# A change to a kernel

A Trainium2 kernel in raw Bass. Each change is traced through the code before it is run; then its result is given, and at the end why.

## The inputs

From the reference program:

~~~python
kernel_name = 'mk_decoder_preln_d4_seqx_r8_3807d6'
~~~

The reference program's inputs, by name, type and shape:

~~~text
x: float32 [16, 128, 128]
ctx_1024: float32 [16, 128, 128]
mask_1xSxS2_if1: int32 [1, 128, 128]
L0_attn_W_qkv: float32 [384, 128]
L0_attn_W_out: float32 [128, 128]
L0_ffn_W_exp: float32 [128, 512]
L0_ffn_b_exp: float32 [512]
L0_ffn_up_weights: float32 [9, 256, 2, 2]
L0_ffn_up_bias: float32 [512]
L0_ffn_down_weights: float32 [9, 256, 2, 2]
L0_ffn_W_con: float32 [512, 128]
L0_ffn_b_con: float32 [128]
L0_ffn_down_bias: float32 [128]
L1_attn_W_el: float32 [128, 24]
L1_attn_b_el: float32 [24]
L1_attn_W_le: float32 [24, 128]
L1_attn_b_le: float32 [128]
L1_xattn_Wq: float32 [128, 128]
L1_xattn_bq: float32 [128]
L1_xattn_Wk: float32 [128, 128]
L1_xattn_bk: float32 [128]
L1_xattn_Wv: float32 [128, 128]
L1_xattn_bv: float32 [128]
L1_xattn_Wo: float32 [128, 128]
L1_xattn_bo: float32 [128]
L1_ffn_Wg: float32 [128, 8]
L1_ffn_bg: float32 [8]
L1_ffn_We: float32 [8, 128, 128]
L1_ffn_be: float32 [8, 128]
L2_attn_Wq: float32 [128, 128]
L2_attn_Wk: float32 [128, 128]
L2_attn_Wv: float32 [128, 128]
L2_attn_Wr: float32 [128, 128]
L2_attn_u_bias: float32 [16, 8]
L2_attn_v_bias: float32 [16, 8]
L2_xattn_Wq: float32 [128, 128]
L2_xattn_Wk: float32 [128, 128]
L2_xattn_Wv: float32 [128, 128]
L2_ffn_W_qkv: float32 [128, 384]
L2_ffn_b_qkv: float32 [384]
L2_ffn_W_gate: float32 [128, 8]
L2_ffn_b_gate: float32 [8]
L2_ffn_W_experts: float32 [8, 128, 128]
L2_ffn_b_experts: float32 [8, 128]
L3_attn_w_qkv: float32 [384, 128]
L3_attn_b_qkv: float32 [384]
L3_attn_w_out: float32 [128, 128]
L3_attn_b_out: float32 [128]
L3_xattn_Wq: float32 [128, 128]
L3_xattn_bq: float32 [128]
L3_xattn_Wk: float32 [128, 128]
L3_xattn_bk: float32 [128]
L3_xattn_Wv: float32 [128, 128]
L3_xattn_bv: float32 [128]
L3_ffn_W_router: float32 [128, 8]
L3_ffn_b_router: float32 [8]
L3_ffn_W1: float32 [8, 128, 512]
L3_ffn_b1: float32 [8, 512]
L3_ffn_W2: float32 [8, 512, 128]
L3_ffn_b2: float32 [8, 128]
~~~

## The kernel

This version passes the check below. Parts that the changes do not touch are left out, as marked.

~~~python
from contextlib import ExitStack
import numpy as np
import concourse.bass as bass
from concourse import mybir
F32 = mybir.dt.float32
BF16 = mybir.dt.bfloat16
I32 = mybir.dt.int32
U32 = mybir.dt.uint32
ALU = mybir.AluOpType
ACT = mybir.ActivationFunctionType
AX = mybir.AxisListType.X
BATCH, SEQ, DIM = 16, 128, 128
# ... lines 13 to 18 stand in the diff
HIDDEN0 = 512
STAGES0 = 9
EXPERTS = 8
FF3 = 512
CODE, DATA = 24, 12
EPS_LN = 1e-5
MASKED = -float(2 ** 100)
CLIP = 1.0 - 1e-7
SCALES = (2, 4, 8, 16, 32)
LN_SHIFT = 2.0 ** 30
LANE_RANGE = range(LANES)
EXP_LN, TANH_ARCTAN = "natural_log_exp_and_others", "sigmoid_and_others"
ORDER_FIRST = {"tensor": "", "vector": "", "scalar": "", "gpsimd": ""}
ORDER_OTHERS = {"tensor": "", "vector": "", "scalar": "", "gpsimd": "", "sync": ""}
class Seen:
    def __init__(self):
        self.count = {}
    def next(self, sem, step=1):
        self.count[sem.num] = self.count.get(sem.num, 0) + step
        return self.count[sem.num]
def interleave(order, programs):
    for lane in order:
        next(programs[int(lane)])
    for program in programs:
        for _ in program:
            pass
def decoder_program(nc, dram, cols, out):
    with ExitStack() as whole:
        stored = whole.enter_context(nc.semaphore("stored"))
# ... lines 48 to 52 left out
        def lane_sems(name):
            return [sem(f"{name}{u}") for u in LANE_RANGE]
        def sb(name, shape, dt=F32, scope=whole):
            return scope.enter_context(nc.sbuf_tensor(name, shape, dt))
        loaded = sem("loaded")
        loaded_later = sem("loaded_later")
        x_kept = lane_sems("x_kept")
        dve_step, act_step, pool_step = sem("dve_step"), sem("act_step"), sem("pool_step")
# ... lines 61 to 64 left out
        x_in = lane_sems("x_in")
# ... lines 66 to 68 left out
        xn_ready = lane_sems("xn_ready")
# ... lines 70 to 80 left out
        right_ready = lane_sems("right_ready")
# ... lines 82 to 86 left out
        bd_ready = lane_sems("bd_ready")
        bd_out = [[sem(f"bd_out{u}_{c}") for c in range(4)] for u in LANE_RANGE]
        bd_back = [[sem(f"bd_back{u}_{c}") for c in range(4)] for u in LANE_RANGE]
# ... lines 90 to 108 left out
        h_psum = lane_sems("h_psum")
        h_ready = lane_sems("h_ready")
        h_odd_ready = lane_sems("h_odd_ready")
        y_taken = lane_sems("y_taken")
        logs_ready = lane_sems("logs_ready")
# ... lines 114 to 117 left out
        x_all = sb("x_all", [SEQ, BATCH * DIM])
        ctx_all = sb("ctx_all", [SEQ, BATCH * DIM])
# ... lines 120 to 130 left out
        bigA = [whole.enter_context(nc.psum_tensor(f"bigA{u}", [128, 1024], F32)) for u in LANE_RANGE]
        bankB = [whole.enter_context(nc.psum_tensor(f"bankB{u}", [128, 512], F32)) for u in LANE_RANGE]
        bankC = [whole.enter_context(nc.psum_tensor(f"bankC{u}", [128, 512], F32)) for u in LANE_RANGE]
# ... lines 134 to 156 left out
        with ExitStack() as scope, nc.Block() as block:
# ... lines 158 to 169 left out
            def _(sp):
                sp.dma_start(pack["first"][:, :], dram["first"]).then_inc(loaded, 16)
                sp.dma_start(rows[:, :], dram["butterfly"]).then_inc(loaded, 16)
                sp.dma_start(mask_raw[:, :], dram["mask"]).then_inc(loaded_later, 16)
                sp.dma_start(x_all[:, :].rearrange("s (b d) -> s b d", b=BATCH),
                             dram["x"].rearrange("b s d -> s b d")).then_inc(loaded_later, 16)
                sp.dma_start(ctx_all[:, :].rearrange("s (b d) -> s b d", b=BATCH),
                             dram["ctx"].rearrange("b s d -> s b d")).then_inc(loaded_later, 16)
                sp.dma_start(pack["later"][:, :], dram["later"]).then_inc(loaded_later, 16)
                sp.wait_ge(loaded_later, 64)
            @block.tensor
            def _(pe):
                seen = Seen()
# ... lines 183 to 205 left out
            def _(dve):
                seen = Seen()
                def link(ins):
                    ins.then_inc(dve_step, 1)
                    dve.wait_ge(dve_step, seen.next(dve_step))
# ... lines 211 to 248 left out
            def _(pool):
                seen = Seen()
                pool.wait_ge(loaded, 32)
                for s in range(STAGES0):
# ... lines 253 to 263 left out
                    pool.wait_ge(pool_step, seen.next(pool_step))
                    last = nc.gpsimd.tensor_tensor(brow[(s + 1) % 2][:, :], brow_t[:, :], brow_s[:, :], ALU.add)
                    last.then_inc(pool_step, 1)
                    pool.wait_ge(pool_step, seen.next(pool_step))
                nc.gpsimd.tensor_copy(brow_t[:, :], brow[STAGES0 % 2][:, :]).then_inc(prep_row, 1)
        end_of_turn()
        def lane_sb(name, shape, dt=F32):
            return [sb(f"{name}{u}", shape, dt) for u in LANE_RANGE]
# ... lines 272 to 274 left out
        ctx = lane_sb("ctx", [SEQ, DIM])
# ... lines 276 to 280 left out
        kX = lane_sb("kX", [DIM, HEADS * SEQ])
        sx = lane_sb("sx", [SEQ, HEADS * SEQ])
        pT = lane_sb("pT", [SEQ, HEADS * SEQ])
        zrel = lane_sb("zrel", [SEQ, HEADS * (SEQ + 1)])
        v32 = lane_sb("v32", [SEQ, HEADS, VPAD])
        oT = lane_sb("oT", [128, 512])
        att = lane_sb("att", [SEQ, DIM])
        attT = lane_sb("attT", [DIM, SEQ])
        stats = lane_sb("stats", [SEQ, 6])
        mv = lane_sb("mv", [SEQ, 2])
        rs = lane_sb("rs", [SEQ, 8])
        nmax = lane_sb("nmax", [SEQ, HEADS])
        hs = lane_sb("hs", [SEQ, 4 * HEADS])
        gate = lane_sb("gate", [SEQ, 64])
        gidx = lane_sb("gidx", [SEQ, 8], U32)
        gT = lane_sb("gT", [32, SEQ])
        golay = lane_sb("golay", [SEQ, DATA * CODE])
        dshift = pT
        def chained(engine, step_sem, seen):
            def link(ins):
# ... lines 301 to 306 stand in the diff
            return t.rearrange("p (h k) -> p h k", h=n)
        def result_bank(u):
            return bigA[u][:, 0:DIM]
        class TensorStages:
            def __init__(self, pe):
                self.pe, self.seen = pe, Seen()
            def wait(self, s):
                self.pe.wait_ge(s, self.seen.next(s))
            def context_transpose(self, u):
                self.wait(x_in[u])
                nc.tensor.transpose(bankC[u][:, 0:128], ctx[u][:, :], ident).then_inc(ctxT_psum[u], 1)
            def norm_transpose(self, u):
                self.wait(xn_ready[u])
                nc.tensor.transpose(bankB[u][:, 0:128], xn[u][:, :], ident).then_inc(xnT_psum[u], 1)
            def normed(self, u):
                self.wait(xnT_ready[u])
            def project_rope(self, u):
                self.normed(u)
                nc.tensor.matmul(bigA[u][:, 0:512], xnT[u][:, :], field("L0_attn_WqksT"), start=True, stop=True)
                nc.tensor.matmul(bigA[u][:, 512:640], xnT[u][:, :], field("L0_attn_WvT"),
# ... lines 327 to 339 left out
            def position_scores(self, u, c):
# ... lines 341 to 345 left out
                else:
                    self.wait(bd_ready[u])
# ... lines 348 to 351 left out
            def scores(self, u, q, mask=None, kind=""):
                if kind == "relative":
                    if q < 2:
                        self.wait(bd_ready[u])
# ... lines 356 to 363 left out
                if q == 0:
                    self.seen.next(right_ready[u])
# ... lines 366 to 382 left out
            def weighted_values(self, u, t, direct=False):
                if t == 0 and direct:
                    self.wait(v_ready[u])
                    self.seen.next(scores_taken[u], 2)
# ... lines 387 to 401 left out
            def attention(self, u, mask=None, kind=""):
                yield self.scores(u, 0, mask, kind)
                yield self.scores(u, 1, mask, kind)
                yield self.transpose_probs(u, 0)
                yield self.scores(u, 2, mask, kind)
                yield self.transpose_probs(u, 1)
                yield self.scores(u, 3, mask, kind)
                yield self.transpose_probs(u, 2)
                yield self.weighted_values(u, 0)
                yield self.transpose_probs(u, 3)
                yield self.weighted_values(u, 1)
                yield self.weighted_values(u, 2)
                yield self.weighted_values(u, 3)
                yield self.values_transpose(u)
                self.wait(att_ready[u])
            def output_transpose(self, u):
                nc.tensor.transpose(bankB[u][:, 0:128], att[u][:, :], ident).then_inc(attT_psum[u], 1)
# ... lines 419 to 426 left out
            def butterfly_hidden(self, u):
# ... lines 428 to 431 left out
                last.then_inc(h_psum[u], 1)
# ... lines 433 to 465 left out
            def linear_experts(self, u, weight, b):
                nc.tensor.matmul(bigA[u][:, b * 512:b * 512 + 512], xnT[u][:, :], quarter(field(weight), b),
                                 start=True, stop=True).then_inc(h_psum[u], 1)
            def mlp_hidden(self, u, e):
# ... lines 470 to 473 left out
                last.then_inc(h_psum[u], 1)
            def mlp_out(self, u, e):
                self.wait(h_odd_ready[u] if e % 2 else h_ready[u])
                if e == 1:
                    self.wait(y_taken[u])
                    self.wait(y_taken[u])
                elif e >= 3:
                    self.wait(y_taken[u])
# ... lines 482 to 487 left out
            def single_scores(self, u):
                self.wait(left_ready[u])
                self.wait(right_ready[u])
                nc.tensor.matmul(result_bank(u), left[u][:, :], right[u][:, :], start=True, stop=True)\
                    .then_inc(scores_psum[u], 1)
            def single_transpose(self, u):
                self.seen.next(scores_taken[u])
# ... lines 495 to 505 left out
            def rope_attention(self, u):
                yield self.norm_transpose(u)
                yield self.project_rope(u)
                yield self.rows_transpose(u)
                yield from self.attention(u, causal_bf)
                yield self.output_transpose(u)
                yield self.output_product(u, "L0_attn_WoT")
            def retention(self, u):
                yield self.decay(u)
                self.seen.next(xn_ready[u])
            def butterfly_mlp(self, u):
                yield self.norm_transpose(u)
                yield self.butterfly_hidden(u)
                yield self.butterfly_out(u)
# ... lines 520 to 526 left out
            def masked_attention(self, u):
# ... lines 528 to 532 left out
                yield from self.attention(u, maskadd_bf)
                yield self.output_transpose(u)
                yield self.output_product(u, "L1_xattn_WoT")
            def linear_mixture(self, u):
# ... lines 537 to 543 left out
                self.seen.next(y_taken[u])
            def relative_attention(self, u):
# ... lines 546 to 551 left out
                yield from self.attention(u, None, "relative")
            def relu_attention(self, u):
# ... lines 554 to 557 left out
                yield from self.attention(u)
            def mixture_and_attention(self, u):
# ... lines 560 to 564 left out
                yield from self.attention(u)
# ... lines 566 to 569 left out
                self.seen.next(y_taken[u])
# ... lines 571 to 579 left out
                self.wait(att_ready[u])
                yield self.output_transpose(u)
                yield self.output_product(u, "L3_attn_w_outT")
            def single_attention(self, u):
                yield self.project_kv(u, "L3_xattn", ctxT)
                yield self.norm_transpose(u)
                self.normed(u)
                yield self.project_q(u, "L3_xattn")
                yield self.single_scores(u)
                yield self.single_transpose(u)
                yield self.single_values(u)
            def mlp_mixture(self, u):
                yield self.norm_transpose(u)
                self.normed(u)
                yield self.router(u, "L3_ffn_W_router", bankC)
                yield self.mlp_hidden(u, 0)
                yield self.mlp_hidden(u, 1)
                for e in range(EXPERTS):
                    if e == 1:
                        yield self.gate_transpose(u)
                        yield self.gate_bias(u, "L3_ffn_b2")
# ... lines 601 to 606 stand in the diff
            def __init__(self, dve):
                self.dve, self.seen = dve, Seen()
            def after(self, ins):
                ins.then_inc(dve_step, 1)
                count = self.seen.next(dve_step)
                yield
                self.dve.wait_ge(dve_step, count)
            def wait(self, s):
                self.dve.wait_ge(s, self.seen.next(s))
            def norm_stats(self, u):
                yield from self.after(nc.vector.bn_stats(stats[u][:, :], x[u][:, :]))
                nc.vector.bn_aggr(mv[u][:, :], stats[u][:, :]).then_inc(var_ready[u], 1)
                yield
                self.wait(var_ready[u])
                yield from self.after(nc.vector.tensor_scalar(rs[u][:, 0:1], mv[u][:, 1:2], EPS_LN, None, ALU.add))
            def norm_apply(self, u):
                self.wait(rstd_ready[u])
                v, r, t = (rs[u][:, i:i + 1] for i in (0, 1, 2))
                yield from self.after(nc.vector.scalar_tensor_tensor(out=t, in0=r, scalar=v, in1=r, op0=ALU.mult, op1=ALU.mult))
                nc.vector.tensor_scalar(xn[u][:, :], x[u][:, :], mv[u][:, 0:1], r, ALU.subtract, ALU.mult)
                yield from self.after(nc.vector.tensor_scalar(t, t, -0.5, 1.5, ALU.mult, ALU.add))
                nc.vector.tensor_scalar(xn[u][:, :], xn[u][:, :], t, None, ALU.mult).then_inc(xn_ready[u], 1)
                yield
# ... lines 630 to 635 stand in the diff
                nc.vector.tensor_tensor(tok[u][:, 0:256], bigA[u][:, 0:256], field("rope_cos"), ALU.mult)
                yield from self.after(nc.vector.tensor_tensor(tok[u][:, 256:512], bigA[u][:, 256:512], field("rope_sin"), ALU.mult))
                nc.vector.tensor_tensor(tok[u][:, 0:256], tok[u][:, 0:256], tok[u][:, 256:512], ALU.add)\
                    .then_inc(qk_ready[u], 1)
                yield
            def heads_of(self, t):
                return t.rearrange("p (h d) -> p h d", h=HEADS)
            def take_right(self, u, source, name, kind):
                src = source[:, 0:128]
                spread, own = over_heads(src, 4), per_head(head_mask[:, 0:4])
                first = by_head(quarter(kX[u], 0), 4)
                if kind == "bias":
                    bias = field(name + "_bk")
                    nc.vector.tensor_scalar(right[u][:, :], src, bias, None, ALU.add).then_inc(right_ready[u], 1)
                    if name == "L3_xattn":
                        return
                    last = nc.vector.scalar_tensor_tensor(out=first, in0=spread, scalar=bias, in1=own,
                                                          op0=ALU.add, op1=ALU.mult)
                elif kind == "relu":
                    nc.vector.tensor_scalar(right[u][:, :], src, 0.0, None, ALU.max).then_inc(right_ready[u], 1)
                    last = nc.vector.scalar_tensor_tensor(out=first, in0=spread, scalar=0.0, in1=own,
                                                          op0=ALU.max, op1=ALU.mult)
                else:
                    nc.vector.tensor_copy(right[u][:, :], src).then_inc(right_ready[u], 1)
# ... lines 660 to 671 left out
                elif kind == "relu":
                    last = nc.vector.tensor_scalar(vo, vh, 0.0, None, ALU.max)
                else:
                    last = nc.vector.tensor_copy(vo, vh)
                last.then_inc(v_ready[u], 1)
            def take_transposed(self, u, source):
                self.wait(qkT_psum[u])
                self.take_right(u, source[u], "", "")
            def position_scores(self, u, c):
                z = by_head(zrel[u][:, :], HEADS)
                if c == 0:
                    yield from self.after(nc.vector.memset(z[:, :, 0:1], 0.0))
                self.wait(bd_low[u])
                high = bankC[u][:, :] if c % 2 else bigA[u][:, 512:1024]
                nc.vector.copy_predicated(z[:, 4 * c:4 * c + 4, 1:SEQ + 1], over_heads(sel_int, 4), by_head(high, 4))\
                    .then_inc(bd_ready[u], 1)
                yield
            def scores_max(self, u, q, relative=False):
                self.wait(scores_psum[u])
                heads = slice(4 * q, 4 * q + 4)
# ... lines 692 to 698 stand in the diff
                yield
            def normalise(self, u):
                self.wait(o_psum[u])
                o = bigA[u][:, 512:1024].rearrange("p (h d) -> p h d", h=HEADS)
                r = hs[u][:, 0:HEADS]
                yield from self.after(nc.vector.reciprocal(r[:, :, None], o[:, :, HDIM:HDIM + 1]))
                ins = nc.vector.tensor_tensor(self.heads_of(att[u][:, :]), o[:, :, 0:HDIM], per_head(r, HDIM), ALU.mult)
                ins.then_inc(att_ready[u], 1)
                yield
                self.wait(att_ready[u])
            def attention(self, u, relative=False):
                for q in range(4):
                    yield from self.scores_max(u, q, relative)
            def add_attention(self, u):
                yield from self.after(nc.vector.tensor_tensor(x[u][:, :], x[u][:, :], att[u][:, :], ALU.add))
            def add_bias(self, u, bias):
                yield from self.after(nc.vector.tensor_tensor(x[u][:, :], x[u][:, :], bias, ALU.add))
            def add_result(self, u):
                self.wait(y_psum[u])
                yield from self.after(nc.vector.tensor_tensor(x[u][:, :], x[u][:, :], result_bank(u), ALU.add))
            def add_gated_bias(self, u):
                self.wait(y_psum[u])
                nc.vector.tensor_tensor(x[u][:, :], x[u][:, :], bankB[u][:, 128:256], ALU.add).then_inc(y_taken[u], 1)
                self.wait(y_taken[u])
            def retain(self, u):
                self.wait(y_psum[u])
                yield from self.after(nc.vector.tensor_tensor(att[u][:, :], xn[u][:, :], result_bank(u), ALU.mult))
                yield from self.after(nc.vector.tensor_tensor(x[u][:, :], x[u][:, :], att[u][:, :], ALU.add))
            def square_context(self, u):
                nc.vector.tensor_tensor(tok[u][:, 0:128], ctx[u][:, :], ctx[u][:, :], ALU.mult)\
# ... lines 729 to 774 left out
            def add_linear_experts(self, u, b):
                self.wait(h_psum[u])
# ... lines 777 to 780 left out
            def mlp_hidden(self, u, e):
                self.wait(h_psum[u])
# ... lines 783 to 788 left out
            def mlp_out(self, u, e):
                self.wait(y_psum[u])
                bank = bankB[u] if e % 2 else bankC[u]
                nc.vector.scalar_tensor_tensor(
                    out=x[u][:, :], in0=bank[:, 128:256], scalar=gate[u][:, e:e + 1],
                    in1=x[u][:, :], op0=ALU.mult, op1=ALU.add).then_inc(y_taken[u], 1)
                self.wait(y_taken[u])
# ... lines 796 to 824 left out
            def log_difference(self, u):
                self.dve.wait_ge(logs_ready[u], self.seen.next(logs_ready[u], 2))
                nc.vector.tensor_tensor(pT[u][:, HALF:], pT[u][:, HALF:], sx[u][:, HALF:], ALU.subtract)\
                    .then_inc(logs_diff_high[u], 1)
# ... lines 829 to 841 left out
            def manifold_normalise(self, u):
# ... lines 843 to 850 left out
                nc.vector.tensor_tensor(self.heads_of(att[u][:, :]), o[:, :, 0:HDIM], per_head(t, HDIM), ALU.mult)\
                    .then_inc(att_ready[u], 1)
                self.seen.next(att_ready[u])
# ... lines 854 to 864 left out
                                                         in1=x[u][:, :], op0=ALU.mult, op1=ALU.add))
                yield
            def finished(self, u):
                nc.vector.tensor_copy(att[u][:, :], x[u][:, :]).then_inc(x_done[u], 1)
            def rope_attention(self, u):
                yield from self.norm_stats(u)
                yield from self.norm_apply(u)
                self.seen.next(xn_ready[u])
                yield from self.rope(u)
                yield self.take_transposed(u, bankC)
                yield from self.attention(u)
                yield from self.normalise(u)
                yield from self.add_result(u)
            def retention(self, u):
                yield self.square_context(u)
                self.seen.next(small_ready[u])
                yield from self.norm_stats(u)
                yield from self.norm_apply(u)
                self.wait(xn_ready[u])
                yield from self.retain(u)
# ... lines 885 to 890 stand in the diff
                yield from self.norm_stats(u)
                yield from self.norm_apply(u)
                yield from self.add_bias(u, field("L1_attn_b_le"))
                yield from self.code_bits(u)
                yield from self.add_result(u)
            def masked_attention(self, u):
                yield from self.norm_stats(u)
                yield self.take_kv(u, "bias", "L1_xattn")
                yield from self.norm_apply(u)
                yield from self.add_bias(u, field("L1_xattn_bo"))
                yield from self.attention(u)
                yield from self.normalise(u)
                yield from self.add_result(u)
            def linear_mixture(self, u):
                yield from self.norm_stats(u)
                yield from self.norm_apply(u)
                yield from self.gates_start(u, "L1_ffn_bg", bankC)
                yield from self.gates_finish(u, True)
                yield from self.add_linear_experts(u, 0)
                yield from self.add_linear_experts(u, 1)
                yield self.add_gated_bias(u)
            def relative_attention(self, u):
# ... lines 913 to 917 left out
                yield from self.attention(u, True)
                yield from self.normalise(u)
                yield from self.add_attention(u)
            def relu_attention(self, u):
# ... lines 922 to 924 left out
                yield from self.attention(u)
                yield from self.normalise(u)
                yield from self.add_attention(u)
            def mixture_and_attention(self, u):
# ... lines 929 to 933 left out
                yield from self.attention(u)
# ... lines 935 to 939 left out
            def geodesic_attention(self, u):
# ... lines 941 to 948 left out
                yield self.log_difference(u)
# ... lines 950 to 959 left out
            def mlp_mixture(self, u):
# ... lines 961 to 963 left out
                for e in range(EXPERTS):
                    if e % 2 == 0:
                        self.seen.next(h_psum[u])
# ... lines 967 to 972 left out
        class ScalarStages:
            def __init__(self, act):
                self.act, self.seen = act, Seen()
                self.link = chained(act, act_step, self.seen)
            def wait(self, s):
                self.act.wait_ge(s, self.seen.next(s))
# ... lines 979 to 1028 left out
                bank = bankC[u] if q % 2 else bankB[u]
                nc.scalar.copy(quarter(pT[u], q), bank[:, :]).then_inc(pT_ready[u], 1)
            def take_values(self, u):
                self.wait(oT_psum[u])
                nc.scalar.copy(oT[u][:, :], bigA[u][:, 0:512]).then_inc(oT_ready[u], 1)
            def attention(self, u, relative=False):
                yield self.exponentials(u, 0, relative)
                yield self.exponentials(u, 1, relative)
                yield self.take_probs(u, 0)
                yield self.exponentials(u, 2, relative)
                yield self.take_probs(u, 1)
                yield self.exponentials(u, 3, relative)
                yield self.take_probs(u, 2)
                yield self.take_probs(u, 3)
                yield self.take_values(u)
            def take_attT(self, u):
                self.wait(attT_psum[u])
                nc.scalar.copy(attT[u][:, :], bankB[u][:, 0:128]).then_inc(attT_ready[u], 1)
            def gelu(self, u):
                self.wait(h_psum[u])
                for c in range(4):
# ... lines 1050 to 1055 stand in the diff
                self.wait(smallT_psum[u])
                nc.scalar.copy(gT[u][0:n, :], bankB[u][0:n, 0:128]).then_inc(smallT_ready[u], 1)
            def gates(self, u):
                self.wait(gate_max[u])
                nc.scalar.activation(gate[u][:, 48:56], gate[u][:, 8:16], ACT.Exp, bias=gate[u][:, 24:25])\
                    .then_inc(gate_exp[u], 1)
            def mlp_hidden(self, u, e):
                self.wait(h_psum[u])
                for c in range(4):
                    i = e * 4 + c
                    last = nc.scalar.activation(kX[u][:, c * 128:c * 128 + 128], bigA[u][:, c * 128:c * 128 + 128],
                                                ACT.Relu, bias=field("L3_ffn_b1")[:, i:i + 1])
                last.then_inc(h_ready[u], 1)
            def unit_norms(self, u):
                self.wait(var_ready[u])
                n2, r = hs[u][:, 0:2 * HEADS], hs[u][:, 2 * HEADS:4 * HEADS]
                self.link(nc.scalar.activation(r, n2, ACT.Ln, scale=LN_SHIFT))
                nc.scalar.activation(r, r, ACT.Exp, scale=-0.5).then_inc(rstd_ready[u], 1)
            def cosine_logs(self, u, half):
                self.wait(scores_taken[u])
                self.wait(scores_taken[u])
# ... lines 1077 to 1079 left out
                nc.scalar.activation(c, c, ACT.Ln, scale=1.0, bias=field("ones")).then_inc(logs_ready[u], 1)
            def angles(self, u):
                load_tables(TANH_ARCTAN)
# ... lines 1083 to 1087 left out
                load_tables(EXP_LN)
# ... lines 1089 to 1096 left out
            def rope_attention(self, u):
                yield from self.norm(u)
                yield self.rope_values(u)
                yield self.take_transposed(u, bankB, HSCALE)
                yield from self.attention(u)
                yield self.take_attT(u)
            def retention(self, u):
                yield self.rstd(u)
            def butterfly_mlp(self, u):
                yield from self.norm(u)
                yield self.gelu(u)
# ... lines 1108 to 1112 left out
            def masked_attention(self, u):
                yield from self.norm(u)
                yield self.take_q(u, "L1_xattn")
                yield from self.attention(u)
# ... lines 1117 to 1122 left out
            def relative_attention(self, u):
# ... lines 1124 to 1127 left out
                yield from self.attention(u, True)
            def relu_attention(self, u):
                yield from self.norm(u)
                yield self.take_q(u, "L2_xattn")
                yield from self.attention(u)
            def mixture_and_attention(self, u):
# ... lines 1134 to 1136 left out
                yield from self.attention(u)
# ... lines 1138 to 1141 left out
                yield self.unit_norms(u)
                yield self.take_transposed(u, bankC, 1.0)
                yield self.cosine_logs(u, 0)
                yield self.cosine_logs(u, 1)
                yield self.angles(u)
                yield self.kernel_values(u, 0)
                yield self.kernel_values(u, 1)
                yield self.take_values(u)
                yield self.take_attT(u)
            def single_attention(self, u):
                yield from self.norm(u)
                yield self.take_q(u, "L3_xattn")
                yield self.single_exp(u)
                yield self.take_attT(u)
            def mlp_mixture(self, u):
                yield from self.norm(u)
                yield self.gates(u)
                yield self.mlp_hidden(u, 0)
                for e in range(2, EXPERTS, 2):
                    self.seen.next(h_psum[u])
# ... lines 1162 to 1167 stand in the diff
            nc.scalar.preload_act_table_set(name)
        class PoolStages:
            def __init__(self, pool):
# ... lines 1171 to 1181 stand in the diff
                nc.gpsimd.tensor_tensor(by_head(quarter(kX[u], q), 4), over_heads(right[u], 4),
                                        per_head(head_mask[:, 4 * q:4 * q + 4]), ALU.mult).then_inc(expanded[u], 1)
            def attention(self, u):
                for q in range(1, 4):
                    yield self.expand(u, q)
            def log_difference(self, u):
# ... lines 1188 to 1203 stand in the diff
            yield from s.relative_attention(u)
            yield from s.relu_attention(u)
            yield from s.mixture_and_attention(u)
            yield from s.geodesic_attention(u)
# ... lines 1208 to 1222 stand in the diff
                    t = TensorStages(pe)
                    interleave(ORDER_FIRST["tensor"], [first_layer(t, u) for u in LANE_RANGE])
# ... lines 1225 to 1232 stand in the diff
                    load_tables(EXP_LN)
                    a = ScalarStages(act)
                    interleave(ORDER_FIRST["scalar"], [first_layer(a, u) for u in LANE_RANGE])
            end_of_turn()
        with ExitStack() as scope:
            all_stats = sb("all_stats", [SEQ, BATCH * 6], F32, scope)
            all_mv = sb("all_mv", [SEQ, BATCH * 2], F32, scope)
            all_r = sb("all_r", [SEQ, 4 * BATCH], F32, scope)
            xh = sx[0]
            head_row = sx[1]
            sn, above = kX[0], kX[1]
            ext = sb("ext", [SEQ, 2], F32, scope)
            sc = sb("sc", [1, 32], F32, scope)
            fr = sb("fr", [DIM, 16], F32, scope)
            scaled = sb("scaled", [DIM, DIM], F32, scope)
            block = scope.enter_context(nc.Block())
            mvv = all_mv[:, :].rearrange("p (b t) -> p b t", t=2)
            var, r0, rt, rr = (all_r[:, i * BATCH:(i + 1) * BATCH] for i in range(4))
            n_first = SCALES[-1] ** 2
            @block.sync
            def _(sp):
                sp.wait_ge(xn_ready[0], 1)
                sp.dma_start(head_row[0:1, 0:n_first], xh[0:n_first // DIM, 0:DIM]).then_inc(loaded, 16)
                sp.wait_ge(loaded, 16)
            @block.vector
            def _(dve):
                seen = Seen()
                link = chained(dve, dve_step, seen)
                for b in range(BATCH):
                    last = nc.vector.bn_stats(all_stats[:, b * 6:b * 6 + 6], x_all[:, b * DIM:b * DIM + DIM])
                link(last)
                for b in range(BATCH):
# ... lines 1265 to 1272 left out
                xv, xo = (t[:, :].rearrange("p (b d) -> p b d", b=BATCH) for t in (x_all, xh))
                link(nc.vector.tensor_tensor(xo, xv, mvv[:, :, 0:1].to_broadcast([SEQ, BATCH, DIM]), ALU.subtract))
                nc.vector.tensor_tensor(xo, xo, per_head(rr, DIM), ALU.mult).then_inc(xn_ready[0], 1)
                dve.wait_ge(xn_ready[0], 1)
# ... lines 1277 to 1330 left out
            def _(act):
                link = chained(act, act_step, Seen())
                load_tables(EXP_LN)
                act.wait_ge(var_ready[0], 1)
                link(nc.scalar.activation(rt, var, ACT.Ln))
                nc.scalar.activation(r0, rt, ACT.Exp, scale=-0.5).then_inc(rstd_ready[0], 1)
                act.wait_ge(small_ready[1], 1)
                nc.scalar.activation(sc[0:1, 13:18], sc[0:1, 8:13], ACT.Ln).then_inc(smallT_ready[1], 1)
                act.wait_ge(small_ready[0], 2)
                nc.scalar.activation(fr[:, 8:9], fr[:, 6:7], ACT.Sin)
                nc.scalar.activation(fr[:, 9:10], fr[:, 7:8], ACT.Sin).then_inc(smallT_ready[0], 1)
            @block.tensor
            def _(pe):
                pe.wait_ge(small_ready[0], 1)
                nc.tensor.transpose(bankB[0][0:1, 0:128], ext[:, 0:1], ident)
                nc.tensor.transpose(bankB[0][0:1, 128:256], ext[:, 1:2], ident).then_inc(smallT_psum[0], 1)
                pe.wait_ge(att_ready[0], 1)
                nc.tensor.matmul(bankC[0][:, 0:1], field("ones_row"), sc[0:1, 25:26], start=True, stop=True)\
                    .then_inc(y_psum[0], 1)
                pe.wait_ge(qk_ready[0], 1)
# ... lines 1351 to 1390 stand in the diff
                    interleave(ORDER_OTHERS["tensor"], [other_layers(t, u) for u in LANE_RANGE])
# ... lines 1392 to 1399 stand in the diff
                    load_tables(EXP_LN)
                    a = ScalarStages(act)
                    interleave(ORDER_OTHERS["scalar"], [other_layers(a, u) for u in LANE_RANGE])
            end_of_turn()
        with nc.Block() as block:
            @block.sync
            def _(sp):
                sp.wait_ge(stored, 16 * BATCH)
def rope_tables():
    freq = 1.0 / 10000.0 ** (np.arange(0, HDIM, 2, dtype=np.float32) / HDIM)
    angle = np.outer(np.arange(SEQ, dtype=np.float32), freq.astype(np.float32))
    emb = np.concatenate([angle, angle], -1).astype(np.float32)
    sign = np.where(np.arange(HDIM) < HDIM // 2, -1.0, 1.0)
    cos, sin = np.cos(emb), np.sin(emb) * sign
    return np.tile(cos, (1, 2 * HEADS)), np.tile(sin, (1, 2 * HEADS))
def position_table():
    freq = (1.0 / 10000.0 ** (np.arange(0, DIM, 2, dtype=np.float32) / DIM)).astype(np.float32)
    pos = np.arange(-(SEQ - 1), SEQ, dtype=np.float32)
    angle = (pos[:, None] * freq[None, :]).astype(np.float32)
    emb = np.zeros((2 * SEQ - 1, DIM), np.float32)
# ... lines 1420 to 1504 left out
def side_by_side(fields):
    where, at = {}, 0
    for name, a in fields.items():
        where[name] = (at, a.shape[1], a.shape[0])
        at += a.shape[1]
    packed = np.zeros((128, at), np.float32)
# ... lines 1511 to 1522 left out
def kernel(**inputs):
# ... lines 1524 to 1528 left out
    arrays = {
# ... lines 1530 to 1532 left out
        "x": np.ascontiguousarray(w["x"]), "ctx": np.ascontiguousarray(w["ctx_1024"]),
# ... lines 1534 to 1537 left out
    dram["shift"] = [nc.dram_tensor(f"shift_{u}", (HEADS, SEQ * (SEQ + 1)), F32, kind="Internal").ap()
                     for u in LANE_RANGE]
    out = nc.dram_tensor("out_0", (BATCH, SEQ, DIM), F32, kind="ExternalOutput").ap()
# ... lines 1541 to 1543 left out
~~~

## The check

Each version is built for the chip and then run in the instruction-level simulator with its race detector on. The run must end, and the outputs must be finite and agree with the reference within bounds. A version can fail by a data race, a semaphore race, a deadlock, NaN or inf, wrong values, a read of memory that it has not written, or a refusal by the build. The simulator fills memory that was never written with NaN and refuses most reads of bytes that still belong to an earlier tile.

## Change 1, to the kernel above

~~~diff
--- before.py
+++ after.py
@@ -13,6 +13,8 @@
 HEADS = 16
 HDIM = DIM // HEADS
 LANES = 2
+ROUNDS = 2
+TURNS = BATCH // (LANES * ROUNDS)
 HALF = HEADS // 2 * SEQ
 QUARTER = HALF // 2
 VPAD = 32
@@ -301,6 +303,8 @@
                 ins.then_inc(step_sem, 1)
                 engine.wait_ge(step_sem, seen.next(step_sem))
             return link
+        def batch_columns(turn, u, i):
+            return bass.ds(turn * (LANES * ROUNDS * DIM) + (i * LANES + u) * DIM, DIM)
         def quarter(t, q):
             return t[:, q * QUARTER:(q + 1) * QUARTER]
         def by_head(t, n):
@@ -601,6 +605,9 @@
                     yield self.mlp_out(u, e)
                     if e + 2 < EXPERTS:
                         yield self.mlp_hidden(u, e + 2)
+                self.seen.next(y_taken[u], 2)
+            def start(self, u):
+                yield
             def finished(self, u):
                 pass
         class VectorStages:
@@ -630,6 +637,7 @@
             def start(self, u):
                 nc.vector.memset(v32[u][:, :, HDIM + 1:VPAD], 0.0)
                 nc.vector.memset(v32[u][:, :, HDIM:HDIM + 1], 1.0)
+                yield
                 self.wait(x_in[u])
             def rope(self, u):
                 self.wait(proj_psum[u])
@@ -692,7 +700,7 @@
                 s = by_head(bigA[u][:, (q % 2) * 512:(q % 2) * 512 + 512], 4)
                 if relative:
                     o = by_head(quarter(sx[u], q), 4)
-                    self.dve.wait_ge(bd_back[u][q], 16)
+                    self.dve.wait_ge(bd_back[u][q], self.seen.next(bd_back[u][q], 16))
                     yield from self.after(nc.vector.tensor_tensor(o, s, by_head(quarter(dshift[u], q), 4), ALU.add))
                     s = o
                 nc.vector.tensor_reduce(nmax[u][:, heads], s, AX, ALU.max, negate=True).then_inc(max_ready[u], 1)
@@ -885,6 +893,7 @@
             def butterfly_mlp(self, u):
                 yield from self.norm_stats(u)
                 yield from self.norm_apply(u)
+                self.seen.next(xn_ready[u])
                 yield from self.add_bias(u, down_bias[:, :])
                 yield from self.add_result(u)
             def filter_and_code(self, u):
@@ -1050,6 +1059,7 @@
                     last = nc.scalar.activation(kX[u][:, c * 128:c * 128 + 128], bigA[u][:, 512 + c * 128:640 + c * 128],
                                                 ACT.Gelu, bias=up_bias[:, c:c + 1])
                 last.then_inc(h_ready[u], 1)
+                load_tables(EXP_LN)
             def skip_linear_experts(self, u):
                 self.seen.next(h_psum[u], 2)
             def take_small(self, u, n):
@@ -1162,6 +1172,9 @@
                     yield self.mlp_hidden(u, e)
                     if e == 2:
                         yield self.take_small(u, EXPERTS)
+                self.seen.next(h_psum[u])
+            def start(self, u):
+                yield
             def finished(self, u):
                 pass
         def load_tables(name):
@@ -1171,11 +1184,10 @@
                 self.pool, self.seen = pool, Seen()
             def wait(self, s):
                 self.pool.wait_ge(s, self.seen.next(s))
-            def load(self, turn):
-                for u in LANE_RANGE:
-                    at = bass.ds(turn * (LANES * DIM) + u * DIM, DIM)
-                    nc.gpsimd.tensor_copy(ctx[u][:, :], ctx_all[:, at])
-                    nc.gpsimd.tensor_copy(x[u][:, :], x_all[:, at]).then_inc(x_in[u], 1)
+            def load(self, turn, u, i):
+                at = batch_columns(turn, u, i)
+                nc.gpsimd.tensor_copy(ctx[u][:, :], ctx_all[:, at])
+                nc.gpsimd.tensor_copy(x[u][:, :], x_all[:, at]).then_inc(x_in[u], 1)
             def expand(self, u, q):
                 if q == 1:
                     self.wait(right_ready[u])
@@ -1188,16 +1200,23 @@
                 self.wait(logs_ready[u])
                 nc.gpsimd.tensor_tensor(pT[u][:, 0:HALF], pT[u][:, 0:HALF], sx[u][:, 0:HALF], ALU.subtract)\
                     .then_inc(logs_diff[u], 1)
-            def store(self, turn, u):
+                self.seen.next(logs_ready[u])
+                self.seen.next(right_ready[u])
+            def store(self, turn, u, i):
                 self.wait(x_done[u])
-                nc.gpsimd.tensor_copy(x_all[:, bass.ds(turn * (LANES * DIM) + u * DIM, DIM)], att[u][:, :])\
-                    .then_inc(x_kept[u], 1)
+                nc.gpsimd.tensor_copy(x_all[:, batch_columns(turn, u, i)], att[u][:, :]).then_inc(x_kept[u], 1)
         def first_layer(s, u):
-            yield from s.rope_attention(u)
-            yield from s.retention(u)
-            yield from s.butterfly_mlp(u)
-            yield s.finished(u)
+            for _ in range(ROUNDS):
+                yield from s.start(u)
+                yield from s.rope_attention(u)
+                yield from s.retention(u)
+                yield from s.butterfly_mlp(u)
+                yield s.finished(u)
         def other_layers(s, u):
+            for _ in range(ROUNDS):
+                yield from layers_1_to_3(s, u)
+        def layers_1_to_3(s, u):
+            yield from s.start(u)
             yield from s.filter_and_code(u)
             yield from s.masked_attention(u)
             yield from s.linear_mixture(u)
@@ -1208,15 +1227,16 @@
             yield from s.single_attention(u)
             yield from s.mlp_mixture(u)
             yield s.finished(u)
-        with nc.Fori(0, BATCH // LANES) as turn:
+        with nc.Fori(0, TURNS) as turn:
             with nc.Block() as block:
                 @block.gpsimd
                 def _(pool):
                     p = PoolStages(pool)
                     def lane(u):
-                        yield from p.attention(u)
-                        yield p.store(turn, u)
-                    p.load(turn)
+                        for i in range(ROUNDS):
+                            yield p.load(turn, u, i)
+                            yield from p.attention(u)
+                            yield p.store(turn, u, i)
                     interleave(ORDER_FIRST["gpsimd"], [lane(u) for u in LANE_RANGE])
                 @block.tensor
                 def _(pe):
@@ -1225,8 +1245,6 @@
                 @block.vector
                 def _(dve):
                     v = VectorStages(dve)
-                    for u in LANE_RANGE:
-                        v.start(u)
                     interleave(ORDER_FIRST["vector"], [first_layer(v, u) for u in LANE_RANGE])
                 @block.scalar
                 def _(act):
@@ -1351,40 +1369,45 @@
                 nc.tensor.matmul(bankC[0][:, 128:256], scaled[:, :], field("dft"), start=True, stop=True)\
                     .then_inc(y_psum[0], 1)
         end_of_turn()
-        with nc.Fori(0, BATCH // LANES) as turn:
+        with nc.Fori(0, TURNS) as turn:
             with nc.Block() as block:
                 @block.gpsimd
                 def _(pool):
                     p = PoolStages(pool)
                     def lane(u):
-                        for _ in range(5):
-                            yield from p.attention(u)
-                        yield p.log_difference(u)
-                        yield p.store(turn, u)
-                    p.load(turn)
+                        for i in range(ROUNDS):
+                            yield p.load(turn, u, i)
+                            for _ in range(5):
+                                yield from p.attention(u)
+                            yield p.log_difference(u)
+                            yield p.store(turn, u, i)
                     interleave(ORDER_OTHERS["gpsimd"], [lane(u) for u in LANE_RANGE])
                 @block.sync
                 def _(sp):
+                    seen = Seen()
                     def write(u, c):
-                        sp.wait_ge(bd_ready[u], c + 1)
+                        sp.wait_ge(bd_ready[u], seen.next(bd_ready[u]))
                         sp.dma_start(dram["shift"][u][4 * c:4 * c + 4].rearrange("h (i c) -> i h c", c=SEQ + 1),
                                      by_head(zrel[u][:, :], HEADS)[:, 4 * c:4 * c + 4, :]).then_inc(bd_out[u][c], 16)
                     def read(u, c):
-                        sp.wait_ge(bd_out[u][c], 16)
+                        sp.wait_ge(bd_out[u][c], seen.next(bd_out[u][c], 16))
                         sp.dma_start(by_head(quarter(dshift[u], c), 4),
                                      dram["shift"][u][4 * c:4 * c + 4, SEQ:SEQ + SEQ * SEQ]
                                      .rearrange("h (i c) -> i h c", c=SEQ)).then_inc(bd_back[u][c], 16)
                     def lane(u):
-                        yield write(u, 0)
-                        for c in range(1, 4):
-                            yield write(u, c)
-                            yield read(u, c - 1)
-                        yield read(u, 3)
+                        for _ in range(ROUNDS):
+                            yield write(u, 0)
+                            for c in range(1, 4):
+                                yield write(u, c)
+                                yield read(u, c - 1)
+                            yield read(u, 3)
                     interleave(ORDER_OTHERS["sync"], [lane(u) for u in LANE_RANGE])
-                    for u in LANE_RANGE:
-                        sp.wait_ge(x_kept[u], 1)
-                        sp.dma_start(out[bass.ds(turn * LANES + u, 1), :, :].rearrange("b s d -> (b s) d"),
-                                     x_all[:, bass.ds(turn * (LANES * DIM) + u * DIM, DIM)]).then_inc(stored, 16)
+                    for i in range(ROUNDS):
+                        for u in LANE_RANGE:
+                            sp.wait_ge(x_kept[u], i + 1)
+                            batch = turn * (LANES * ROUNDS) + (i * LANES + u)
+                            sp.dma_start(out[bass.ds(batch, 1), :, :].rearrange("b s d -> (b s) d"),
+                                         x_all[:, batch_columns(turn, u, i)]).then_inc(stored, 16)
                 @block.tensor
                 def _(pe):
                     t = TensorStages(pe)
@@ -1392,8 +1415,6 @@
                 @block.vector
                 def _(dve):
                     v = VectorStages(dve)
-                    for u in LANE_RANGE:
-                        v.start(u)
                     interleave(ORDER_OTHERS["vector"], [other_layers(v, u) for u in LANE_RANGE])
                 @block.scalar
                 def _(act):
~~~

### Trace

1. Hunks in order.
 - Constants: `ROUNDS = 2`, `TURNS = 16 // 4 = 4`.
 - `batch_columns` gives a 128-column slice of `x_all`/`ctx_all`.
 - PE: `seen.next(y_taken[u], 2)` at the end of `mlp_mixture`, and an empty `start`.
 - DVE: `start` becomes a generator.
 - DVE: `bd_back` wait is counted by `seen`.
 - DVE: `seen.next(xn_ready[u])` in `butterfly_mlp`.
 - ACT: `load_tables(EXP_LN)` after Gelu; `seen.next(h_psum[u])` after `mlp_mixture`; an empty `start`.
 - Pool: `load` and `store` take `(turn, u, i)`; `log_difference` counts `logs_ready` and `right_ready` once more.
 - `first_layer`/`other_layers` run two rounds per lane, so tiles x, ctx, att, v32, xn, kX, pT and all lane semaphores are reused inside a turn.
 - Both `Fori` loops run TURNS trips; SP counts `bd_ready`/`bd_out` and stores four batches per turn.

2. Indices. `turn * 512 + (i * 2 + u) * 128`: turn 0 gives columns 0, 128 (i=0) and 256, 384 (i=1); turn 3 gives 1536, 1664, 1792, 1920, ending at 2048 = 16·128. `batch = turn * 4 + (i * 2 + u)` runs 0..15, each once. `stored` receives 4 turns × 4 DMAs × 16 = 256, and the last wait is `16 * BATCH` = 256. These agree.

3. Program order. Every ORDER string is empty, so `for lane in order` does nothing and each engine runs lane 0's two rounds, then lane 1's. Could an engine be stuck on a lane another has not reached? Pool emits lane 0: load, expands, store, load, expands, store, then lane 1; PE, DVE, ACT and SP take the same lane order. SP reaches `x_kept` only after its lanes. No wait in lane 0 needs lane 1. The four engine classes passed through `first_layer` all have usable `start` generators.

4. Round handover of x, ctx and att. DVE: `nc.vector.tensor_copy(att, x).then_inc(x_done[u], 1)`; Pool waits `x_done` ≥ 1, copies att to `x_all`, then loads ctx and x and raises `x_in` to 2. Does DVE overwrite att while Pool reads it? DVE waits `x_in` ≥ 2 before round 2. The GPSIMD page of the Trainium skill warns that Pool cores are not mutually ordered, but an instruction completes only after all cores finish and each core takes its shares in order. Store and load also touch the same partitions core by core, so a completed x copy implies the store was read. Closed by `self.wait(x_in[u])`.

5. Readers of ctx. DVE squares it before `x_done`. PE transposes it behind `x_in`; its product reaches DVE through the later y results, before `x_done`. The round-2 load cannot pass those reads.

6. v32 memsets in round 2 run before the `x_in` wait. Is PE still reading v32? DVE has by then passed `o_psum` and later `y_psum` waits, produced by PE after the values were read. Only pad columns HDIM upward are touched. Closed.

7. First-layer counts at round end. `xn_ready` rises 3 (rope, retention, butterfly). PE: `norm_transpose`, `seen.next`, `norm_transpose` = 3. DVE: next, wait, added next = 3; so round 2's retention waits 5, which is exactly its own second norm. `var_ready`: one per `norm_stats` and one wait each. `att_ready`: one increment, one DVE wait, one PE wait. `right_ready`: one, taken by Pool at q == 1 and by PE at q == 0. `h_psum`: one, taken by Gelu.

8. `y_taken` in `mlp_mixture`: 8 expert increments plus 1 gated bias = 9. PE waits two at e=1, one each at e=3..7 = 7, plus the added 2 = 9. DVE waits after each increment. Aligned.

9. `h_psum` in `mlp_mixture`: PE raises 8. ACT: wait for e=0, then next plus wait for 2, 4, 6 = 7, plus the added one = 8. DVE's even skips are printed; its odd waits are left out of the class list but `mlp_hidden` waits one each, giving 8. `h_ready` and `h_odd_ready`: 4 each against 4 even and 4 odd `mlp_out` waits.

10. Pool counts. `right_ready`: five `attention` calls give 5 waits; `take_right` for L3_xattn also increments before its `return`, a sixth, matched by the added next. `logs_ready`: `cosine_logs` runs twice; Pool wait 1 plus next 1 = 2; DVE `next(..., 2)`. Round 2 waits 3 and 4 respectively. Good.

11. The relative shift. `bd_ready` rises 4 per round; SP takes 4 per round, so round 2 waits 5..8. `bd_out[u][c]` and `bd_back[u][c]` go 16, 32, with SP and DVE both stepping by 16. Could round 2's write to `dram["shift"]` overtake round 1's read? It waits `bd_ready` ≥ 5, which DVE raises after waiting all four `bd_back` at 16. The DMA page of the Trainium skill says full counts mean landed data. The zrel overwrite is behind the same chain, since each read waited `bd_out`. `dshift` is pT; its earlier users end before that DVE step.

12. PSUM reuse. Round 2's `context_transpose` writes bankC; round 1's last bankC reader is DVE `mlp_out` (e=6), before `x_done`, hence before `x_in` = 2. Round 2's rope writes bigA after `xnT_ready`, behind DVE's last `add_result` and ACT's Gelu reads. Closed.

13. Tables. After Gelu, round 2 needs Exp and Ln; the added load restores that set. The ScalarE page of the Trainium skill says a missing function gives wrong results, which a pass of the compiler back end normally prevents by a load before every activation that needs one. Geodesic already restores EXP_LN after `angles`.

14. Single attention's counts of `scores_taken`, on ACT and DVE, lie in left-out lines: ACT waits `scores_taken` four times per geodesic, while PE's `single_transpose` also counts that semaphore. Whether ACT counts the single increment cannot be decided; no printed line shows a mismatch.

15. SP output. `x_kept[u]` ≥ i + 1 matches Pool's in-order stores, and `x_all` columns are disjoint between rounds. Operands keep their earlier kinds: Pool touches only SBUF.

16. Weighing. Every printed trailing count balances. The riskiest new access is Pool's reload of x and ctx beside round 1's tail, closed by `x_done` and `x_in`. The residual risk is an uncounted trailing increment in the unseen single-attention lines, which would show as a race. The forecast is a pass.

Verdict before the run: it passes the check (chance of passing: 77 in 100).

### Result

The version passed the check.

## Why change 1 passed

A near version failed with a data race:

~~~text
RaceCondition: Single-core race (core 0)
READ(xn0) without proper synchronization with prior op WRITE(xn0) which is DVE instruction #157, but this READ is only synchronized with DVE instructions through #156.
Prior Instruction I-921 : DVE TensorScalarPtr wait:S[dve_step]>=30 out=[dt.float32@xn0_set:[[128, 128], [1, 128]]] in=[dt.float32@xn0_set:[[128, 128], [1, 128]], dt.float32@rs0_set+2:[[8, 128], [1, 1]]] op0=AluOpType.mult reverse0=False op1=AluOpType.bypass reverse1=False apply_transpose=False is_tensor_scalar_addr=False is_scalar_tensor_tensor=False is_tensor_tensor_scan=False negate_second_output=False  update:S[xn_ready0]++1
[cut]
~~~

From that version to this one:

~~~diff
--- before.py
+++ after.py
@@ -606,4 +606,5 @@
                     if e + 2 < EXPERTS:
                         yield self.mlp_hidden(u, e + 2)
+                self.seen.next(y_taken[u], 2)
             def start(self, u):
                 yield
@@ -893,4 +894,5 @@
                 yield from self.norm_stats(u)
                 yield from self.norm_apply(u)
+                self.seen.next(xn_ready[u])
                 yield from self.add_bias(u, down_bias[:, :])
                 yield from self.add_result(u)
@@ -1058,4 +1060,5 @@
                                                 ACT.Gelu, bias=up_bias[:, c:c + 1])
                 last.then_inc(h_ready[u], 1)
+                load_tables(EXP_LN)
             def skip_linear_experts(self, u):
                 self.seen.next(h_psum[u], 2)
@@ -1170,4 +1173,5 @@
                     if e == 2:
                         yield self.take_small(u, EXPERTS)
+                self.seen.next(h_psum[u])
             def start(self, u):
                 yield
@@ -1197,4 +1201,6 @@
                 nc.gpsimd.tensor_tensor(pT[u][:, 0:HALF], pT[u][:, 0:HALF], sx[u][:, 0:HALF], ALU.subtract)\
                     .then_inc(logs_diff[u], 1)
+                self.seen.next(logs_ready[u])
+                self.seen.next(right_ready[u])
             def store(self, turn, u, i):
                 self.wait(x_done[u])
~~~

The easiest break is a lane counter reused in a second round, and the near version broke there. In one `first_layer` round, `xn_ready[u]` rises three times, once each in rope attention, retention and the butterfly MLP.

Without `self.seen.next(xn_ready[u])` in `butterfly_mlp`, DVE counts only two per round. Round 2's `rope_attention` then counts 3 and `retention` waits for 4. Round 2's rope norm already reached 4, so the wait does not cover the retention norm's own write, which raises 5. `retain` then reads `xn`. With the line, the wait is 5.

The message names the write, with `update:S[xn_ready0]++1`, and a read covered only through #156. Its `wait:S[dve_step]>=30` fits: the printed `after` calls give 7 + 6 + 6 in round 1, then 7 in round 2's rope and 4 in its retention norm, 30 in all. The reader is cut, so `retain` is likely rather than named. No other printed wait orders them: PE's `decay`, whose body is left out, precedes its `xn_ready` count.

The deciding rule comes from the message, and the Trainium skill's VectorE page agrees that program order does not make a same-engine read-after-write safe. Four of the other five added lines correct similar carried state, that is counters; the fifth, `load_tables(EXP_LN)`, restores the table set. The near version lacks them too, but no run shown leaves out any of them alone.

On a chip. No chip run of this version is shown, and a pass in the simulator leaves that open.

The trace in hindsight. Step 7 decided it, with "round 2's retention waits 5", which is right. Step 3 is false where it says "The four engine classes passed through `first_layer`": three are passed, Tensor, Vector and Scalar, because Pool has its own `lane`. Steps 8 and 10 lean partly on left-out lines, for DVE's `mlp_mixture` gated bias and the sender of the fifth `right_ready`. Step 9 leans on them for who raises `h_odd_ready`. Step 14 stayed open on `scores_taken`; the passing run settles it for the simulator only. The step 16 choice of riskiest access, the x and ctx reload, is not where the near version broke.

To carry over. When a block is repeated under counters kept by `seen`, count every increment of each semaphore per round against every engine's counted steps, including trailing increments no one waits on, since a lag of one lets the next round's wait pass early.
